# Moving the output projection and LayerNorm moments of the first eight token tiles from the second stage into the attention plan, with re-ordered head shares and key loads

A Trainium2 kernel in raw Bass, reviewed for correctness before it was run.

## The reference

~~~python
import numpy as np
import jax
import jax.numpy as jnp
def _softmax(x, axis=-1):
    return jax.nn.softmax(x, axis=axis)
def _gelu(x):
    return jax.nn.gelu(x, approximate=True)
def _silu(x):
    return jax.nn.silu(x)
def _sigmoid(x):
    return jax.nn.sigmoid(x)
def _layernorm(x, axis=-1, eps=1e-05):
    m = jnp.mean(x, axis=axis, keepdims=True)
    v = jnp.var(x, axis=axis, keepdims=True)
    return (x - m) / jnp.sqrt(v + eps)
def _scatter_add(tgt, idx, src, axis=0):
    return tgt.at[idx].add(src)
def _segment_sum(src, seg, n):
    return jax.ops.segment_sum(src, seg, n)
kernel_name = 'mk_prb_d2_jaxref_r8_dec247'
def setup_inputs(seed: int=0):
    np.random.seed(seed)
    _w = jnp.asarray
    def _L0_attn_setup():
        import jax, jax.numpy as jnp
        import numpy as np
        E2M1_GRID = jnp.array([0.0, 0.5, 1.0, 1.5, 2.0, 3.0, 4.0, 6.0], dtype=jnp.float32)
        E2M1_MIDS = (E2M1_GRID[1:] + E2M1_GRID[:-1]) / 2.0
        FP4_MAX = 6.0
        FP8_E4M3_MAX = 448.0
        def nvfp4_quant_dequant(w):
            O, I = w.shape
            w16 = w.reshape(O, I // 128, 8, 16)
            amax128 = jnp.max(jnp.abs(w16), axis=(-2, -1))
            outer = amax128 / (FP4_MAX * FP8_E4M3_MAX)
            outer = jnp.where(outer > 0, outer, 1.0)
            amax16 = jnp.max(jnp.abs(w16), axis=-1)
            inner = amax16 / FP4_MAX / outer[..., None]
            inner = inner.astype(jnp.float8_e4m3fn).astype(jnp.float32)
            scale = outer[..., None] * inner
            safe = jnp.where(scale > 0, scale, 1.0)[..., None]
            code = w16 / safe
            a = jnp.abs(code)
            idx = jnp.searchsorted(E2M1_MIDS, a)
            q = E2M1_GRID[idx] * jnp.sign(code)
            return (q * scale[..., None]).reshape(O, I)
        key = jax.random.key(seed)
        k0, k1, k2 = jax.random.split(key, 3)
        B, S, H = (2, 256, 256)
        hidden_states = jax.random.normal(k0, (B, S, H), dtype=jnp.float32)
        w_qkv = jax.random.normal(k1, (3 * H, H), dtype=jnp.float32) * 0.023
        w_o = jax.random.normal(k2, (H, H), dtype=jnp.float32) * 0.023
        w_qkv = nvfp4_quant_dequant(w_qkv)
        w_o = nvfp4_quant_dequant(w_o)
        return {'hidden_states': hidden_states, 'w_qkv': w_qkv, 'w_o': w_o}
    _L0_attn_in = _L0_attn_setup()
    def _L0_ffn_setup():
        import jax, jax.numpy as jnp
        import numpy as np
        TOP_K = 2
        key = jax.random.key(seed)
        k0, k1, k2, k3 = jax.random.split(key, 4)
        B, S, D, E, H = (4, 128, 256, 16, 128)
        x = jax.random.normal(k0, (B, S, D), jnp.float32) * 0.02
        Wg = jax.random.normal(k1, (E, D), jnp.float32) * 0.02
        balance_bias = jnp.zeros((E,), jnp.float32)
        W1 = jax.random.normal(k2, (E, D, H), jnp.float32) * 0.02
        W2 = jax.random.normal(k3, (E, H, D), jnp.float32) * 0.02
        return {'x': x, 'Wg': Wg, 'balance_bias': balance_bias, 'W1': W1, 'W2': W2}
    _L0_ffn_in = _L0_ffn_setup()
    def _L1_attn_setup():
        import jax, jax.numpy as jnp
        import numpy as np
        D_MODEL = 256
        key = jax.random.key(seed)
        kx, kw, kb = jax.random.split(key, 3)
        B, T, D = (4, 512, D_MODEL)
        x = jax.random.normal(kx, (B, T, D), dtype=jnp.float32)
        scale = 1.0 / np.sqrt(D)
        W = jax.random.uniform(kw, (D, 3 * D), dtype=jnp.float32, minval=-scale, maxval=scale)
        b = jax.random.uniform(kb, (3 * D,), dtype=jnp.float32, minval=-scale, maxval=scale)
        return {'x': x, 'W': W, 'b': b}
    _L1_attn_in = _L1_attn_setup()
    def _L1_ffn_setup():
        import jax, jax.numpy as jnp
        import numpy as np
        TOP_K = 4
        key = jax.random.key(seed)
        ks = jax.random.split(key, 8)
        B, S, D, E, H, HS = (2, 256, 256, 16, 128, 512)
        scaled = lambda k, shape, fan: jax.random.normal(k, shape, jnp.float32) * fan ** (-0.5)
        return {'x': jax.random.normal(ks[0], (B, S, D), jnp.float32), 'w_router': scaled(ks[1], (D, E), D), 'we1': scaled(ks[2], (E, D, H), D), 'we3': scaled(ks[3], (E, D, H), D), 'we2': scaled(ks[4], (E, H, D), H), 'ws1': scaled(ks[5], (D, HS), D), 'ws3': scaled(ks[6], (D, HS), D), 'ws2': scaled(ks[7], (HS, D), HS)}
    _L1_ffn_in = _L1_ffn_setup()
    _d = {'L0_attn_hidden_states': _L0_attn_in['hidden_states'], 'L0_attn_w_qkv': _L0_attn_in['w_qkv'], 'L0_attn_w_o': _L0_attn_in['w_o'], 'L0_ffn_Wg': _L0_ffn_in['Wg'], 'L0_ffn_balance_bias': _L0_ffn_in['balance_bias'], 'L0_ffn_W1': _L0_ffn_in['W1'], 'L0_ffn_W2': _L0_ffn_in['W2'], 'L1_attn_W': _L1_attn_in['W'], 'L1_attn_b': _L1_attn_in['b'], 'L1_ffn_w_router': _L1_ffn_in['w_router'], 'L1_ffn_we1': _L1_ffn_in['we1'], 'L1_ffn_we3': _L1_ffn_in['we3'], 'L1_ffn_we2': _L1_ffn_in['we2'], 'L1_ffn_ws1': _L1_ffn_in['ws1'], 'L1_ffn_ws3': _L1_ffn_in['ws3'], 'L1_ffn_ws2': _L1_ffn_in['ws2']}
    _x0 = _d['L0_attn_hidden_states']
    _d['L0_attn_hidden_states'] = jax.random.normal(jax.random.fold_in(jax.random.key(seed), 1), (1, 2048, 256), dtype=_x0.dtype)
    del _x0
    return _d
def reference(L0_attn_hidden_states, L0_attn_w_qkv, L0_attn_w_o, L0_ffn_Wg, L0_ffn_balance_bias, L0_ffn_W1, L0_ffn_W2, L1_attn_W, L1_attn_b, L1_ffn_w_router, L1_ffn_we1, L1_ffn_we3, L1_ffn_we2, L1_ffn_ws1, L1_ffn_ws3, L1_ffn_ws2):
    def _L0_attn_ref(hidden_states, w_qkv, w_o):
        import jax, jax.numpy as jnp
        import numpy as np
        E2M1_GRID = jnp.array([0.0, 0.5, 1.0, 1.5, 2.0, 3.0, 4.0, 6.0], dtype=jnp.float32)
        E2M1_MIDS = (E2M1_GRID[1:] + E2M1_GRID[:-1]) / 2.0
        FP4_MAX = 6.0
        FP8_E4M3_MAX = 448.0
        def nvfp4_quant_dequant(w):
            O, I = w.shape
            w16 = w.reshape(O, I // 128, 8, 16)
            amax128 = jnp.max(jnp.abs(w16), axis=(-2, -1))
            outer = amax128 / (FP4_MAX * FP8_E4M3_MAX)
            outer = jnp.where(outer > 0, outer, 1.0)
            amax16 = jnp.max(jnp.abs(w16), axis=-1)
            inner = amax16 / FP4_MAX / outer[..., None]
            inner = inner.astype(jnp.float8_e4m3fn).astype(jnp.float32)
            scale = outer[..., None] * inner
            safe = jnp.where(scale > 0, scale, 1.0)[..., None]
            code = w16 / safe
            a = jnp.abs(code)
            idx = jnp.searchsorted(E2M1_MIDS, a)
            q = E2M1_GRID[idx] * jnp.sign(code)
            return (q * scale[..., None]).reshape(O, I)
        B, S, H = hidden_states.shape
        num_heads = 16
        head_dim = H // num_heads
        qkv = jnp.einsum('bsh,oh->bso', hidden_states, w_qkv)
        qkv = qkv.reshape(B, S, 3, num_heads, head_dim)
        qkv = jnp.transpose(qkv, (2, 0, 3, 1, 4))
        q, k, v = (qkv[0], qkv[1], qkv[2])
        scale = 1.0 / jnp.sqrt(jnp.float32(head_dim))
        scores = jnp.einsum('bhqd,bhkd->bhqk', q, k) * scale
        causal = jnp.tril(jnp.ones((S, S), dtype=bool))
        scores = jnp.where(causal, scores, jnp.finfo(scores.dtype).min)
        probs = jax.nn.softmax(scores, axis=-1)
        attn = jnp.einsum('bhqk,bhkd->bhqd', probs, v)
        attn = jnp.transpose(attn, (0, 2, 1, 3)).reshape(B, S, H)
        return jnp.einsum('bsh,oh->bso', attn, w_o)
    def _L0_ffn_ref(x, Wg, balance_bias, W1, W2):
        import jax, jax.numpy as jnp
        import numpy as np
        TOP_K = 2
        B, S, D = x.shape
        E = Wg.shape[0]
        xf = x.reshape(-1, D)
        T = xf.shape[0]
        gate_logits = xf @ Wg.T
        gate_scores = jax.nn.sigmoid(gate_logits + balance_bias)
        topk_scores, topk_idx = jax.lax.top_k(gate_scores, TOP_K)
        topk_scores = topk_scores / (topk_scores.sum(-1, keepdims=True) + 1e-06)
        combine = jnp.zeros((T, E), xf.dtype).at[jnp.arange(T)[:, None], topk_idx].add(topk_scores)
        h = jax.nn.silu(jnp.einsum('td,edh->teh', xf, W1))
        out = jnp.einsum('teh,te,ehd->td', h, combine, W2)
        return out.reshape(B, S, D)
    def _L1_attn_ref(x, W, b):
        import jax, jax.numpy as jnp
        import numpy as np
        D_MODEL = 256
        qkv = x @ W + b
        q, k, v = jnp.split(qkv, 3, axis=-1)
        qn = q / jnp.linalg.norm(q, axis=1, keepdims=True)
        kn = k / jnp.linalg.norm(k, axis=1, keepdims=True)
        kv = jnp.sum(kn * v, axis=1, keepdims=True)
        return qn * kv
    def _L1_ffn_ref(x, w_router, we1, we3, we2, ws1, ws3, ws2):
        import jax, jax.numpy as jnp
        import numpy as np
        TOP_K = 4
        B, S, D = x.shape
        T = B * S
        E = w_router.shape[1]
        xt = x.reshape(T, D)
        probs = jax.nn.softmax(xt @ w_router, axis=-1)
        top_w, top_i = jax.lax.top_k(probs, TOP_K)
        top_w = top_w / jnp.sum(top_w, axis=-1, keepdims=True)
        cw = jnp.zeros((T, E), xt.dtype).at[jnp.arange(T)[:, None], top_i].add(top_w)
        g = jax.nn.silu(jnp.einsum('td,edh->teh', xt, we1)) * jnp.einsum('td,edh->teh', xt, we3)
        g = g * cw[:, :, None]
        moe_out = jnp.einsum('teh,ehd->td', g, we2)
        shared = jax.nn.silu(xt @ ws1) * (xt @ ws3) @ ws2
        k = TOP_K
        out = shared / (k + 1) + moe_out * (k / (k + 1))
        return out.reshape(B, S, D)
    x = L0_attn_hidden_states
    xn = _layernorm(x, axis=-1)
    x = x + _L0_attn_ref(xn, L0_attn_w_qkv, L0_attn_w_o) + _L0_ffn_ref(xn, L0_ffn_Wg, L0_ffn_balance_bias, L0_ffn_W1, L0_ffn_W2)
    xn = _layernorm(x, axis=-1)
    x = x + _L1_attn_ref(xn, L1_attn_W, L1_attn_b) + _L1_ffn_ref(xn, L1_ffn_w_router, L1_ffn_we1, L1_ffn_we3, L1_ffn_we2, L1_ffn_ws1, L1_ffn_ws3, L1_ffn_ws2)
    return x
_drawn_inputs = setup_inputs
def setup_inputs(seed=0):
    import zlib
    import numpy as np
    out = dict(_drawn_inputs(seed))
    spreads = {'L0_ffn_balance_bias': (0.0, 1.703)}
    factors = {'L0_attn_w_qkv': 4.097,
     'L0_attn_w_o': 4.103,
     'L1_attn_b': 8.0,
     'L0_ffn_Wg': 4.732,
     'L0_ffn_W1': 3.829,
     'L0_ffn_W2': 3.702}
    for name, (base, spread) in spreads.items():
        noise = np.random.default_rng([zlib.crc32(name.encode()), seed]).standard_normal(out[name].shape)
        drawn = base * np.exp(spread * noise) if base else spread * noise
        out[name] = jnp.asarray(drawn.astype(out[name].dtype))
    for name, factor in factors.items():
        out[name] = (out[name] * factor).astype(out[name].dtype)
    return out
~~~

## The kernel before

This version passed the check below.

Parts that the change does not touch are left out, as marked.

~~~python
from contextlib import ExitStack
import concourse.bass as bass
from concourse import mybir
ALU = mybir.AluOpType
ACT = mybir.ActivationFunctionType
F32 = mybir.dt.float32
BF16 = mybir.dt.bfloat16
I32 = mybir.dt.int32
U32 = mybir.dt.uint32
AX_X = mybir.AxisListType.X
P = 128
S = 2048
D = 256
T = S // P
KH = D // P
CH = 512
C = S // CH
TC = CH // P
NH = 16
HD = D // NH
HG = 4
NG = NH // HG
E = 16
HID = 128
HS = 512
# ... lines 26 to 28 left out
EPAD = 8
XW = D + 2
CAP = S + P
YRING = 4
W_PIECES = E // 2 + 1
IN_RANGE = "the routing counts from zero and takes the minimum with E - 1"
ROW_IN_RANGE = "a region holds every token and P rows more, and the minimum with E * CAP is taken"
EPS = 1e-5
NEG = -1e30
PARTS = 3
Q_PART = [0, 0, 0, 1, 1, 2]
K_PART = [0, 1, 2, 0, 1, 0]
TERMS = len(Q_PART)
KROWS = TERMS * HD
MDMA = PARTS
MROWS = KROWS + PARTS
class Steps:
    def __init__(self, eng, sem):
        self.eng, self.sem, self.n = eng, sem, 0
    def __call__(self, instruction):
        instruction.then_inc(self.sem, 1)
        self.n += 1
    def sync(self):
        self.eng.wait_ge(self.sem, self.n)
    def then(self, instruction):
        self(instruction)
        self.sync()
class Memory:
    def __init__(self, nc, ctx):
        self.nc, self.ctx = nc, ctx
    def sb(self, name, shape, dt=F32):
        return self.ctx.enter_context(self.nc.sbuf_tensor(name, shape, dt))
    def ps(self, name, shape, dt=F32):
        return self.ctx.enter_context(self.nc.psum_tensor(name, shape, dt))
    def sem(self, name):
        return self.ctx.enter_context(self.nc.semaphore(name))
    def scratch(self, name, shape, dt=F32):
        return self.nc.dram_tensor(name, shape, dt, kind="Internal").ap()
def inverse_deviation(dve, step, stat, c, std_wanted, std_ready):
    var, std, tmp = stat["var"], stat["std"], stat["tmp"]
    cs = slice(c * TC, (c + 1) * TC)
    dve.wait_ge(std_wanted, c + 1)
    dve.wait_ge(std_ready, c + 1)
    step.then(dve.reciprocal(std[:, cs], std[:, cs]))
# ... lines 73 to 75 left out
    step.then(dve.tensor_tensor(std[:, cs], std[:, cs], tmp[:, cs], ALU.mult))
def normalized(dve, step, x, xn, stat, i):
    step(dve.tensor_scalar(xn[:, i, 0:D], x[:, i, :], stat["mv"][:, i, 0:1], stat["std"][:, i:i + 1],
                           ALU.subtract, ALU.mult))
def norm_stats(dve, step, x, stat, c, std_wanted):
    tiles = range(c * TC, (c + 1) * TC)
    for i in tiles:
# ... lines 83 to 87 left out
    dve.tensor_scalar(stat["var"][:, c * TC:(c + 1) * TC], stat["mv"][:, c * TC:(c + 1) * TC, 1], EPS, None,
                      ALU.add).then_inc(std_wanted, 1)
def norm_apply(dve, step, x, xn, stat, c, std_wanted, std_ready):
    inverse_deviation(dve, step, stat, c, std_wanted, std_ready)
    for i in range(c * TC, (c + 1) * TC):
# ... lines 93 to 202 left out
def chunk_slots(dve, step, r, c, ranks_ready, slots_ready):
# ... lines 204 to 216 left out
    step.then(dve.tensor_reduce(r["slotf"][:, :, cs], r["placed"], AX_X, ALU.add))
    dve.tensor_copy(r["slot"][:, :, cs], r["slotf"][:, :, cs]).then_inc(slots_ready, 1)
def choice_margins(dve, r, margins_ready):
    best = r["best"]
# ... lines 221 to 253 left out
PB = 4
def load_keys(eng, m, g, tokens, done):
    for t in range(TERMS):
        src = m.qk_parts[K_PART[t], D + g * HG * HD:D + (g + 1) * HG * HD, tokens]
# ... lines 258 to 269 left out
CLEAR = 16
TURNED = 16
BLOCKS_BEFORE_ROW = {0: [8], 3: [9], 6: [10], 9: [11], 11: [12], 13: [13], 16: [14, 15]}
def clear(eng, m, buf, first, last, done):
    width = buf.shape[1]
    for at in range(first, last, CLEAR):
# ... lines 276 to 316 left out
TURN_AHEAD = 5
RANKS_AT = 18
FIRST_ROWS = 10
LOAD_AHEAD = 4
PROBS, ROW_BANKS, XS = 6, 3, 4
WEIGHTS_AT = 8
DISPATCH_AT = 12
MOE_START = 56
MOE_SPACE = 4.25
SUM_SPACE = 3
MOE_STEPS = (("x", 0), ("h", 1), ("y", 2))
ROW_COST, TURN_COST, EXP_COST = 0.1, 1.0, 0.2
ACT_LOW, DVE_LOW, LAG, LEAD, PV_LAG = 0.3, 0.8, -3, 4, 4
HOP, DRAIN, SWITCH = 0.035, 0.165, 0.095
SENT, LANDED, MOVED = 1.8, 2.2, 3.6
def row_units(pairs):
# ... lines 333 to 350 left out
    return rows
def row_pace(rows, exps, deadlines, live):
    def row_cost(u):
        return TURN_COST if u[0] in ("turn", "rank") else ROW_COST + len(u[3]) * u[3][0][3] / CH
# ... lines 355 to 365 left out
def attention_plan():
# ... lines 367 to 387 left out
    def run_pe(cost, after, values=False):
# ... lines 389 to 391 left out
        return run("PE", cost, *after) + DRAIN
    def bank():
        return [holder[-ROW_BANKS]] if len(holder) >= ROW_BANKS else []
    def before_exp():
# ... lines 396 to 514 left out
    while True:
# ... lines 516 to 518 left out
        busy = clock["ACT"] - now >= ACT_LOW, clock["DVE"] - now >= DVE_LOW
        late = at["exp"] < len(exps) and upto[at["row"]] < pace[at["exp"]] - LAG
        alone = at["row"] == len(rows) and at["moe"] == len(moe)
        rank = {"exp": 1 if alone else 3 if busy[0] else 0, "pv": 2 if at["exp"] - 2 * at["pv"] < PV_LAG + 1 else 0.2,
                "row": (4 if busy[1] else 1) - 1.5 * late, "moe": 0.5}
        choices = []
        for kind in before:
            after = before[kind]()
            if after is not None:
                wait = max([end[event] for event in after] + [now]) - now
                choices.append(((wait > 0.02, wait if wait > 0.02 else 0, rank[kind]), kind, after))
        if not choices:
            break
        _, kind, after = min(choices, key=lambda choice: choice[0])
        place[kind](after)
    while at["sum"] < len(closing):
        add_sum()
    return plan
SHARE_STEPS = (("gather", 3), ("invert", 13), ("return", 14), ("spread", 17), ("share", 28))
SHARES_FROM, SHARES_SPACE = 290, 2
def with_shares(plan):
    exps = [u for u in plan if u[0] == "exp"]
    due, at, n = [], 0, 0
    for u in plan:
        if u[0] == "exp":
            at += 1
        elif u[0] == "pv":
            g, c, k, _ = exps[2 * u[1]][1:]
            if g % 2 and k == TC * (c + 1) - 1 and n + 1 < len(SHARES):
                assert SHARES[n] == (g // 2, c)
                due += [(max(at + later, SHARES_FROM + SHARES_SPACE * n) if name == "share" else at + later, name, n)
                        for name, later in SHARE_STEPS]
                n += 1
    due.sort(key=lambda step: step[0])
    out, at = [], 0
    for u in plan:
        out.append(u)
        if u[0] == "exp":
            at += 1
            while due and due[0][0] <= at:
                out.append(due.pop(0)[1:])
    return out + [step[1:] for step in due]
SHARES = [(k, c) for k in range(2) for c in range(C)]
NOT_ROWS = ("exp", "pv", "sum", "fetch", *(name for name, _ in SHARE_STEPS))
def divisors_out(eng, m, g, c):
    k, half = g // 2, g % 2
    eng.wait_ge(m.o_copied, g * C + c + 1)
    for h in range(HG):
        eng.dma_start(m.den[k * C + c, (half * HG + h) * CH:(half * HG + h + 1) * CH].unsqueeze(0),
                      m.o_now[32 * h + HD:32 * h + HD + 1, :]).then_inc(m.o_moved, 16)
def heads_home(eng, m, g, c):
    k, half, cs = g // 2, g % 2, slice(c * CH, (c + 1) * CH)
    eng.wait_ge(m.o_copied, g * C + c + 1)
    for h in range(HG):
        home = (half * HG + h) * HD
        eng.dma_start(m.o_t[home:home + HD, 2 * k, cs], m.o_now[32 * h:32 * h + HD, :]).then_inc(m.o_moved, 16)
MOVES, SPREADS = 16 * 2 * HG, 16 * NH // 2
def gather_divisors(eng, m, n):
    k, c = SHARES[n]
    eng.wait_ge(m.o_moved, MOVES * ((2 * k + 1) * C + c + 1))
    eng.dma_start(m.divisor, m.den[n, :].rearrange("(p j) -> p j", p=P)).then_inc(m.o_hops, 16)
# ... lines 580 to 582 left out
def spread_divisors(eng, m, n):
    k, c = SHARES[n]
    eng.wait_ge(m.o_hops, 32 * n + 32)
    for h in range(NH // 2):
        eng.dma_start(m.o_t[h * HD:(h + 1) * HD, 2 * k + 1, c * CH:(c + 1) * CH],
                      m.rec[n, h * CH:(h + 1) * CH].unsqueeze(0).to_broadcast([HD, CH])).then_inc(m.o_spread, 16)
def invert_divisors(dve, m, n):
    dve.wait_ge(m.o_hops, 32 * n + 16)
    dve.reciprocal(m.divisor, m.divisor).then_inc(m.inverted, 1)
def share_heads(dve, m, n):
    k, c = SHARES[n]
    cs = slice(c * CH, (c + 1) * CH)
    dve.wait_ge(m.o_spread, SPREADS * (n + 1))
    dve.tensor_tensor(m.o_t[:, 2 * k, cs], m.o_t[:, 2 * k, cs], m.o_t[:, 2 * k + 1, cs], ALU.mult).then_inc(m.shared, 1)
def stage_first(nc, m, a):
    plan = with_shares(attention_plan())
    exps = [u for u in plan if u[0] == "exp"]
    rows = [u for u in plan if u[0] not in NOT_ROWS]
    turns = [u for u in plan if u[0] == "turn"]
    row_of = {u[0:2]: n for n, u in enumerate(rows) if u[0] in "xhy"}
    rank_at = rows.index(("rank",))
    assert plan[TURNED - 1] == ("turn", 0, 0) and all(u[0] == "max" for u in plan[:TURNED - 1])
    with ExitStack() as ctx:
        l = Memory(nc, ctx)
        qs, ks = m.qs, m.ks
        NPB = PROBS
        probs = l.sb("probs", [P, NPB, 2, CH])
        part_max = [l.sb(f"part_max{b}", [P, HG, TC, C]) for b in range(2)]
        neg_max = l.sb("neg_max", [P, HG * TC])
        max_rest = l.sb("max_rest", [HG * TC, P])
        max_parts = [l.sb(f"max_parts{b}", [HG * TC, PARTS, P], BF16) for b in range(2)]
        XB = XS
# ... lines 615 to 623 left out
        NSM = ROW_BANKS
# ... lines 625 to 656 left out
        rows_in = [l.sem(f"b_rows_in{b}") for b in range(2)]
        st_done, exp_done, pv_done = l.sem("b_st_done"), l.sem("b_exp_done"), l.sem("b_pv_done")
        row_done, row_used = l.sem("b_row_done"), l.sem("b_row_used")
        neg_ready, parts_ready = l.sem("b_neg_ready"), l.sem("b_parts_ready")
        step_sem, pool_sem = l.sem("b_dve"), l.sem("b_pool")
# ... lines 662 to 664 left out
        h_used, hid_ready = l.sem("moe0_h_used"), l.sem("moe0_hid_ready")
        w1_placed = l.sem("moe0_w1_placed")
        masked = l.sem("b_masked")
        gathered = [l.sem(f"moe0_gathered{b}") for b in range(2)]
        summed = l.sem("moe0_summed")
        block = ctx.enter_context(nc.Block(no_gpsimd_drain=True))
        def last_pv(g, c):
            return (max(n for n, u in enumerate(exps) if u[1:3] == (g, c)) + 1) // 2
        def ends_pair(m):
            return exps[2 * m][3] == TC * (exps[2 * m][2] + 1) - 1
        def masked_upto(at):
            return sum(u[3] >= TC * u[2] for u in exps[:at + 1])
        def used(n):
            return sum(u[0] != "h" for u in rows[:n + 1])
        def rows_out(eng, n, c):
            eng.wait_ge(parts_ready, n + 1)
            for part in range(PARTS):
                eng.dma_start(qs[c][KROWS + part:KROWS + part + 1, :, :].rearrange("r h t -> r (h t)"),
                              max_parts[n % 2][:, part, :]).then_inc(rows_in[n % 2], 16)
        @block.sync
        def _(sp):
            for c in range(C):
                sp.dma_start(m.x[:, c * TC:(c + 1) * TC, :],
                             a["x"][0, c * CH:(c + 1) * CH, :].rearrange("(i p) d -> p i d", p=P)).then_inc(x_first[c], 16)
            sp.wait_ge(consts16, 1)
            sp.dma_start(ks[0][KROWS:MROWS, :, :].rearrange("r h (j t) -> r (h j) t", t=P),
                         m.ones16[0:PARTS, :].unsqueeze(1).to_broadcast([PARTS, HG * T, P])).then_inc(ones_in[0], 16)
            for n in range(4 * C):
                c, o = n // 4, n % 4
                sp.wait_ge(low_ready, n + 1)
                sp.dma_start(m.qk_parts[:, o * P:(o + 1) * P, c * CH:(c + 1) * CH].rearrange("r p t -> p r t"),
                             split[:, n % PB, :, :]).then_inc(m.parts_out[n % len(m.parts_out)], 16)
                if c > 0 and o == 1:
                    load_first_group(sp, m, c - 1)
            load_first_group(sp, m, C - 1)
            sp.wait_ge(qk_done, 4 * C)
            sp.dma_start(ks[1][KROWS:MROWS, :, :].rearrange("r h (j t) -> r (h j) t", t=P),
                         m.ones16[0:PARTS, :].unsqueeze(1).to_broadcast([PARTS, HG * T, P])).then_inc(ones_in[1], 16)
            n = 0
            for u in plan:
                if u[0] == "pv" and ends_pair(u[1]):
                    g, c = exps[2 * u[1]][1:3]
                    if g + 1 < NG:
                        sp.wait_ge(pv_done, u[1] + 1)
                        load_queries(sp, m, g + 1, c, q_in[c])
                    if (g, c) != (NG - 1, C - 1):
                        divisors_out(sp, m, g, c)
                        heads_home(sp, m, g, c)
                elif u[0] == "gather":
                    if u[1] == 0:
                        sp.wait_ge(slots_ready, TOP0 + 1)
                        for k in range(KH):
                            sp.dma_start(m.wo[k], a["w_o_t"][k * P:(k + 1) * P, :]).then_inc(m.wo_in, 16)
                    gather_divisors(sp, m, u[1])
                elif u[0] == "return":
                    return_divisors(sp, m, u[1])
                elif u[0] == "spread":
                    spread_divisors(sp, m, u[1])
                elif u[0] == "turn":
                    g, c = u[1:3]
                    if n:
                        rows_out(sp, n, c)
                    n += 1
                    if g + 1 < NG and c == (1 if g == 0 else 2):
                        if g >= 1:
                            sp.wait_ge(pv_done, last_pv(g - 1, C - 1))
                        load_keys(sp, m, g + 1, slice(0, S), k_in[(g + 1) % 2])
                    if (g, c) == (1, 0):
                        clear(sp, m, m.xd1, E * CAP // P, E * CAP // P + 1, m.cleared[1])
            for b in range(2):
                sp.wait_ge(rows_in[b], 16 * MDMA * len(turns) // 2)
        @block.gpsimd
        def _(pool):
            step = Steps(pool, pool_sem)
            step(pool.memset(m.zeros[:, :], 0.0))
            step(pool.memset(m.zero16[:, :], 0.0))
            step(pool.memset(m.ident[:, :], 0.0))
            step.sync()
            pool.memset(m.ones_f[:, :], 1.0).then_inc(zero_ready, 1)
            step(pool.affine_select(out=m.ident[:, :], in_=m.ident[:, :], compare_op=ALU.not_equal, fill=1.0,
# ... lines 745 to 767 left out
            def load(j):
                if j < NT0:
                    if j >= XB:
                        pool.wait_ge(row_done, row_of["x", j - XB] + 1)
                    pool.dma_start(xs[:, j % XB, :], m.xd0[j * P:(j + 1) * P, :]).then_inc(x_in[j % XB], 16)
            experts = {}
            def place_weights(j):
                if j == 0:
                    pool.wait_ge(m.moe0_w_in, 32)
                    pool.wait_ge(slots_ready, TOP0 + 1)
                if j % 8 == 0:
                    loaded = nc.values_load_multi_w_load_instructions(
# ... lines 780 to 782 left out
                if j >= 1:
                    pool.wait_ge(row_done, row_of["h", j - 1] + 1)
                pool.tensor_copy(w1_now[:, :, :], m.w1[:, :, bass.ds(experts.pop(j), 1), :]).then_inc(w1_placed, 1)
            at = 0
            for u in plan:
                if u[0] == "exp":
# ... lines 789 to 800 left out
                    if sent == len(rows_to_send):
                        pool.wait_ge(dispatched, 16 * TOP0 * T)
                        for j in range(3):
                            load(j)
# ... lines 805 to 815 left out
                elif u[0] == "h":
# ... lines 817 to 819 left out
                    if j >= 2:
                        pool.wait_ge(row_done, row_of["y", j - 2] + 1)
                    pool.tensor_tensor(hid_t[:, j % 2, :], h_tanh[:, j % 2, :], h_copy[:, j % 2, :],
                                       ALU.mult).then_inc(hid_ready, 1)
                    if j + 1 < NT0:
                        place_weights(j + 1)
                elif u[0] == "y":
                    j = u[1]
                    pool.wait_ge(row_used, used(row_of["y", j]))
                    pool.dma_start(m.yd0[j * P:(j + 1) * P, :], ys[:, j % XB, :]).then_inc(y_out[j % XB], 16)
                elif u[0] == "fetch":
# ... lines 831 to 834 left out
                    if i >= 2:
                        pool.wait_ge(summed, (i - 1) * TOP0)
                    pool.wait_ge(exp_done, at)
                    pool.indirect_dma_start(out=yg[:, i % 2, k, :], out_offset=None, in_=m.yd0,
# ... lines 839 to 841 left out
        def _(act):
            def copy_output(at):
                g, c = exps[at][1:3]
                act.wait_ge(pv_done, (at + 1) // 2)
                if (g, c) != (0, 0):
                    act.wait_ge(m.o_moved, MOVES * (g * C + c))
# ... lines 848 to 853 left out
            def root(c):
                act.wait_ge(std_wanted, c + 1)
                act.activation(stat["std"][:, c * TC:(c + 1) * TC], stat["var"][:, c * TC:(c + 1) * TC],
                               ACT.Sqrt).then_inc(std_ready, 1)
# ... lines 858 to 866 left out
            def exp_of_gate(c):
                cs = slice(c * TC, (c + 1) * TC)
                act.wait_ge(logit_ready, c + 1)
                act.activation(scores[:, cs, :], scores[:, cs, :], ACT.Exp, scale=-1.0).then_inc(exp_ready, 1)
            def high(n):
                act.wait_ge(qk_done, n + 1)
# ... lines 873 to 913 left out
            for u in plan:
                if u[0] == "exp":
# ... lines 916 to 924 left out
                    if at >= NPB:
                        act.wait_ge(pv_done, (at - NPB) // 2 + 1)
                    act.activation(probs[:, at % NPB, :, off:CH], ps_st[at % 2][:, :, off:CH], ACT.Exp,
                                   scale=HD ** -0.5).then_inc(exp_done, 1)
# ... lines 929 to 931 left out
                elif u[0] == "h":
                    j = u[1]
                    act.wait_ge(row_done, row_of["h", j] + 1)
                    if j >= 2:
                        act.wait_ge(hid_ready, j - 1)
                    bank = ps_row[row_of["h", j] % NSM]
                    act.activation(h_tanh[:, j % 2, :], bank[:, 0:P], ACT.Tanh, scale=0.5)
                    act.copy(h_copy[:, j % 2, :], bank[:, 0:P]).then_inc(h_used, 1)
        @block.vector
        def _(dve):
# ... lines 942 to 1005 left out
            for u in plan:
                if u[0] in ("exp", "fetch"):
                    if n > rank_at:
                        next(routing, None)
                        next(routing, None)
                    continue
                if u[0] == "invert":
                    invert_divisors(dve, m, u[1])
                    continue
                if u[0] == "share":
                    share_heads(dve, m, u[1])
                    continue
                if u[0] in ("pv", "gather", "return", "spread"):
                    continue
                if u[0] == "sum":
                    i = u[1]
                    dve.wait_ge(gathered[i % 2], 16 * TOP0 * (i // 2 + 1))
                    for k in range(TOP0):
                        dve.scalar_tensor_tensor(m.x[:, i, :], yg[:, i % 2, k, :], m.r["weight"][:, i, k:k + 1],
                                                 m.x[:, i, :], ALU.mult, ALU.add).then_inc(summed, 1)
                        dve.wait_ge(summed, i * TOP0 + k + 1)
                    continue
                n += 1
                before_row(n)
                if u[0] == "h":
                    continue
                if u[0] == "rank":
                    next(routing)
                    continue
                dve.wait_ge(row_done, n + 1)
                bank = ps_row[n % NSM]
                if u[0] == "x":
                    dve.tensor_copy(xs_t[:, u[1] % 2, :, :],
                                    bank[:, 0:D].rearrange("p (k t) -> p k t", k=KH)).then_inc(row_used, 1)
                elif u[0] == "y":
                    j = u[1]
                    if j >= XB:
                        dve.wait_ge(y_out[j % XB], 16 * (j // XB))
                    dve.tensor_copy(ys[:, j % XB, :], bank[:, 0:D]).then_inc(row_used, 1)
                elif u[0] == "max":
                    g, c, pieces = u[1:]
                    h, i, j, w = pieces[0]
                    k = len(pieces)
                    if reduced >= 2:
                        dve.wait_ge(neg_ready, reduced - 1)
                    dve.tensor_reduce(part_max[reduced % 2][:, h:h + k, i, j:j + 1],
                                      bank[:, 0:k * w].rearrange("p (h w) -> p h w", h=k),
                                      AX_X, ALU.max).then_inc(row_used, 1)
                    after = [v for v in rows[n + 1:] if v[0] == "max"][:1]
                    if not after or after[0][1:3] != (g, c):
                        dve.wait_ge(row_used, used(n))
                        dve.tensor_reduce(neg_max[:, :], part_max[reduced % 2][:, :, :, 0:c + 1].rearrange("p h i j -> p (h i) j"),
                                          AX_X, ALU.max, negate=True).then_inc(neg_ready, 1)
                        reduced += 1
                else:
# ... lines 1061 to 1064 left out
                    step.then(dve.tensor_copy(parts[:, 0, :], turned_ps))
                    dve.tensor_tensor(max_rest[:, :], turned_ps, parts[:, 0, :], ALU.subtract).then_inc(row_used, 1)
                    dve.wait_ge(row_used, used(n))
                    step.then(dve.tensor_copy(parts[:, 1, :], max_rest[:, :]))
                    dve.tensor_tensor(parts[:, 2, :], max_rest[:, :], parts[:, 1, :],
# ... lines 1070 to 1073 left out
        def _(pe):
# ... lines 1075 to 1077 left out
            def parts_there(g, c):
# ... lines 1079 to 1085 left out
                if c == 0:
                    pe.wait_ge(k_in[g % 2], 16 * TERMS * ((g + 1) // 2))
            def values():
                at = state["pv"]
# ... lines 1090 to 1100 left out
                for q in range(HG):
                    mm = pe.matmul(ps_o[32 * q:32 * q + HD + 1, off:CH], m.v_all[:, k, g * HG + q, :],
                                   probs[:, (at + q // 2) % NPB, q % 2, off:CH], start=False,
                                   stop=(k == TC * (c + 1) - 1), tile_position=(0, 32 * q))
                mm.then_inc(pv_done, 1)
                state["pv"] += 2
            def bank_free(n):
                if n < NSM:
                    return
# ... lines 1110 to 1112 left out
                else:
                    pe.wait_ge(row_used, used(n - NSM))
            def turn_tokens(c):
                pe.wait_ge(xn_ready, c + 1)
# ... lines 1117 to 1153 left out
            for u in plan:
# ... lines 1155 to 1182 left out
                bank = ps_row[n % NSM]
                if u[0] == "max":
                    g, c, pieces = u[1:]
                    parts_there(g, c)
                    bank_free(n)
                    for at, (h, i, j, w) in enumerate(pieces):
                        cols = bank[:, at * w:(at + 1) * w]
                        mm = pe.matmul(cols, qs[c][0:KROWS, h, i * P:(i + 1) * P],
                                       ks[g % 2][0:KROWS, h, j * CH:j * CH + w], start=True, stop=(j < c))
                        if j == c:
                            mm = pe.matmul(cols[:, w - P:w], m.ident16[:, :], m.mask16[:, :],
                                           start=False, stop=True)
                elif u[0] == "rank":
                    bank_free(n)
                    mm = route_ranks(pe, r, masks_ready)
                elif u[0] == "turn":
                    bank_free(n)
                    pe.wait_ge(neg_ready, state["turn"] + 1)
                    state["turn"] += 1
                    mm = pe.transpose(bank[0:HG * TC, 0:P], neg_max[:, :], m.ident[:, :])
                elif u[0] == "x":
                    j = u[1]
                    if j == 0:
                        pe.wait_ge(m.moe0_w_in, 32)
                    if j % 8 == 0:
                        loaded = nc.values_load_multi_w_load_instructions(
                            m.r["tile_e"][0:1, EPAD + j:EPAD + j + 8], engines=[mybir.EngineType.PE], min_val=0,
                            max_val=E - 1, skip_runtime_bounds_check_because=IN_RANGE)[1]
                        experts.update({j + n: e for n, e in enumerate(loaded)})
                    bank_free(n)
                    pe.wait_ge(x_in[j % XB], 16 * (j // XB + 1))
                    for k in range(KH):
                        mm = pe.transpose(bank[:, k * P:(k + 1) * P], xs[:, j % XB, k * P:(k + 1) * P], m.ident[:, :])
                elif u[0] == "h":
                    j = u[1]
                    bank_free(n)
                    pe.wait_ge(row_used, used(row_of["x", j]))
                    pe.wait_ge(w1_placed, j + 1)
                    for k in range(KH):
# ... lines 1222 to 1230 left out
def rolled(eng, lag, tiles, unroll, tick, ahead=lambda j: None):
# ... lines 1232 to 1241 left out
    for j in range(stop, tiles + lag):
        if j % unroll == 0:
            ahead(j)
        tick(j, j % unroll)
def shared_tail(pe, m, bank, i):
    cols = bank[:, i % 2 * D:(i % 2 + 1) * D]
    for s in range(HS // P):
# ... lines 1249 to 1252 left out
def stage_experts(nc, m, out):
    tiles, top, xd, yd = NT1, TOP1, m.xd1, m.yd1
    W1 = 2 * HID
    U = YRING
    BODY = 16
    with ExitStack() as ctx:
# ... lines 1259 to 1393 left out
        def _(pool):
# ... lines 1395 to 1397 left out
            for j in range(tiles + 3):
                if j < tiles:
                    pool.wait_ge(x_in[j % U], 16 * (j // U + 1))
                    pool.tensor_scalar(home[:, j:j + 1], xs[:, j % U, D + 1:XW], ring[:, j % U:j % U + 1], None,
                                       ALU.max).then_inc(home_ready, 1)
                k = j - 3
                if k >= 0:
# ... lines 1405 to 1444 left out
TAIL_FIRST, TAIL_BEFORE = 6, 14
ROOT_BEFORE = 7
def stage_second(nc, m, a):
    with ExitStack() as ctx:
        l = Memory(nc, ctx)
        DP = D + 1
# ... lines 1451 to 1479 left out
        W = TC * E
# ... lines 1481 to 1566 left out
        def _(act):
            def root_of(c):
                act.wait_ge(std_wanted, c + 1)
                act.activation(stat["std"][:, c * TC:(c + 1) * TC], stat["var"][:, c * TC:(c + 1) * TC],
                               ACT.Sqrt).then_inc(std_ready, 1)
# ... lines 1572 to 1575 left out
            def normalize(i):
                act.activation(xn[:, i, 0:D], m.x[:, i, :], ACT.Identity, bias=shift[:, i:i + 1],
                               scale=stat["std"][:, i:i + 1]).then_inc(xn_ready, 1)
            heads_home(act, m, NG - 1, C - 1)
            for c in range(C):
# ... lines 1581 to 1601 left out
        def _(dve):
            step = Steps(dve, step_sem)
            def statistics(j):
                dve.wait_ge(added, j + 1)
                dve.bn_stats(stat["bn"][:, j, :], m.x[:, j, :]).then_inc(bn_ready, 1)
            def aggregates(j):
                dve.wait_ge(bn_ready, j + 1)
                dve.bn_aggr(stat["mv"][:, j, :], stat["bn"][:, j, :]).then_inc(mv_ready, 1)
            def variances(c):
                cs = slice(c * TC, (c + 1) * TC)
                dve.wait_ge(mv_ready, (c + 1) * TC)
                dve.tensor_scalar(stat["var"][:, cs], stat["mv"][:, cs, 1], EPS, None, ALU.add).then_inc(std_wanted, 1)
            def shifts(c):
                cs = slice(c * TC, (c + 1) * TC)
                dve.scalar_tensor_tensor(shift[:, cs], stat["mv"][:, cs, 0], -1.0, stat["std"][:, cs], ALU.mult,
                                         ALU.mult).then_inc(shift_ready, 1)
            def project(i):
                dve.wait_ge(w_done, i + 1)
                dve.tensor_tensor(m.x[:, i, :], ps_w[i % 2], m.x[:, i, :], ALU.add).then_inc(added, 1)
            def tile(i):
                first = i // TC * TC
                project(i)
# ... lines 1624 to 1632 left out
            def scales(c):
                inverse_deviation(dve, step, stat, c, std_wanted, std_ready)
                shifts(c)
            def best_of(c):
                dve.wait_ge(l_done, (c + 1) * TC)
                chunk_best(dve, step, r, c, ps_l[c], masks_ready)
            def slots_of(c):
                chunk_slots(dve, step, r, c, ranks_ready, slots_ready)
            last = len(SHARES) - 1
            step(dve.tensor_copy(inside[:, :, :], m.within[:, :].rearrange("p (e i) -> p e i", i=T)[:, :, 0:TC + 1]))
            step(dve.memset(m.tile_row[:, :], 0))
            step(dve.tensor_scalar(given[:, 0, :, 0], m.iota_f[:, 0:E], float(CAP), None, ALU.mult))
            for i in range(0, 5):
                tile(i)
            scales(0)
            for i in range(5, 8):
                tile(i)
            invert_divisors(dve, m, last)
            tile(8)
            scales(1)
            tile(9)
            best_of(0)
            tile(10)
            share_heads(dve, m, last)
            slots_of(0)
            tile(11)
            tile(12)
            scales(2)
            tile(13)
            best_of(1)
            tile(14)
            tile(15)
            slots_of(1)
            scales(3)
            best_of(2)
            slots_of(2)
            best_of(3)
            step.sync()
            choice_margins(dve, r, logit_ready)
            slots_of(3)
# ... lines 1673 to 1717 left out
            def weighted():
# ... lines 1719 to 1721 left out
                dve.sem_inc(wq_ready, 1)
            def moved(first, last):
                step.then(dve.tensor_tensor(m.x[:, first:last, :], m.x[:, first:last, :],
                                            bq[:, :].unsqueeze(1).to_broadcast([P, last - first, D]), ALU.add))
# ... lines 1726 to 1764 left out
        def _(pe):
# ... lines 1766 to 1779 left out
                    mm.then_inc(l_done, 1)
            def ranks(c):
                chunk_ranks(pe, r, c, masks_ready).then_inc(ranks_ready, 1)
            def add_gram(tiles):
                for i in tiles:
                    for k in range(KH):
                        mm = pe.matmul(ps_g[k], xn[:, i, k * P:(k + 1) * P], xn[:, i, 0:DP],
                                       start=(i == 0), stop=(i == T - 1))
                return mm
            def project(tiles):
                for i in tiles:
                    pe.wait_ge(m.shared, C + i // TC + 1)
                    if i >= 2:
                        pe.wait_ge(added, i - 1)
                    for k in range(KH):
                        mm = pe.matmul(ps_w[i % 2], m.o_t[:, 2 * k, i * P:(i + 1) * P], m.wo[k],
                                       start=(k == 0), stop=(k == KH - 1))
                    mm.then_inc(w_done, 1)
            pe.wait_ge(m.wo_in, 16 * KH)
            project(range(0, 7))
            turn(range(0, 2))
            project(range(7, 8))
            turn(range(2, 4))
            project(range(8, 10))
            pe.wait_ge(w_in, 32)
            pe.wait_ge(ones_ready, 1)
            score(range(0, 4))
            project(range(10, 11))
            add_gram(range(0, 2))
            turn(range(4, 6))
            ranks(0)
            add_gram(range(2, 3))
            turn(range(6, 8))
            project(range(11, 12))
            score(range(4, 8))
            project(range(12, 13))
            add_gram(range(3, 4))
            project(range(13, 14))
            add_gram(range(4, 5))
            project(range(14, 15))
            turn(range(8, 10))
            add_gram(range(5, 6))
            project(range(15, 16))
            turn(range(10, 12))
            ranks(1)
            score(range(8, 12))
            add_gram(range(6, 10))
            turn(range(12, 14))
            ranks(2)
            turn(range(14, 16))
            add_gram(range(10, 12))
            pe.wait_ge(added, T)
            score(range(12, 16))
            add_gram(range(12, 16)).then_inc(gram_done, 1)
            ranks(3)
            pe.wait_ge(s_in, 32)
            def shared(n):
                c, s = units[n]
                if n >= 2:
# ... lines 1839 to 1923 left out
def kernel(L0_attn_hidden_states, L0_attn_w_qkv, L0_attn_w_o, L0_ffn_Wg, L0_ffn_balance_bias, L0_ffn_W1, L0_ffn_W2,
# ... lines 1925 to 1940 left out
    a = {name: nc.dram_tensor(f"in_{name}", v.shape, mybir.dt.from_np(v.dtype), kind="ExternalInput").ap()
         for name, v in arrays.items()}
    out = nc.dram_tensor("out", (1, S, D), F32, kind="ExternalOutput").ap()
# ... lines 1944 to 1947 left out
~~~

## The change

The output projection of token tiles 0 to 7, its residual add and the LayerNorm statistics for those tiles now run inside the first stage's plan. They use the rotating `ps_row` banks while the last exponentials keep ScalarE busy. Shares are re-ordered through `SHARES_AT` so that the heads of chunks 0 and 1 are divided first. The second stage then projects only tiles 8 to 15, pre-loads its counters by `BEFORE_LAST`, and can begin turning and normalizing chunk 0 at once.

~~~diff
--- before.py
+++ after.py
@@ -534,9 +534,12 @@
     while at["sum"] < len(closing):
         add_sum()
     return plan
 SHARE_STEPS = (("gather", 3), ("invert", 13), ("return", 14), ("spread", 17), ("share", 28))
-SHARES_FROM, SHARES_SPACE = 290, 2
+SHARES_AT = {0: 290, 4: 291, 1: 293, 5: 294, 2: 306, 3: 308, 6: 312}
+PROJECT_AT = (297, 299, 301, 303, 305, 307, 309, 311)
+MOMENTS_AT = (306, 313)
+BEFORE_LAST = len(PROJECT_AT)
 def with_shares(plan):
     exps = [u for u in plan if u[0] == "exp"]
     due, at, n = [], 0, 0
     for u in plan:
@@ -545,11 +548,12 @@
         elif u[0] == "pv":
             g, c, k, _ = exps[2 * u[1]][1:]
             if g % 2 and k == TC * (c + 1) - 1 and n + 1 < len(SHARES):
                 assert SHARES[n] == (g // 2, c)
-                due += [(max(at + later, SHARES_FROM + SHARES_SPACE * n) if name == "share" else at + later, name, n)
+                due += [(max(at + later, SHARES_AT[n]) if name == "share" else at + later, name, n)
                         for name, later in SHARE_STEPS]
                 n += 1
+    due += [(at, "project", i) for i, at in enumerate(PROJECT_AT)] + [(at, "moments", c) for c, at in enumerate(MOMENTS_AT)]
     due.sort(key=lambda step: step[0])
     out, at = [], 0
     for u in plan:
         out.append(u)
@@ -558,9 +562,9 @@
             while due and due[0][0] <= at:
                 out.append(due.pop(0)[1:])
     return out + [step[1:] for step in due]
 SHARES = [(k, c) for k in range(2) for c in range(C)]
-NOT_ROWS = ("exp", "pv", "sum", "fetch", *(name for name, _ in SHARE_STEPS))
+NOT_ROWS = ("exp", "pv", "sum", "fetch", "moments", *(name for name, _ in SHARE_STEPS))
 def divisors_out(eng, m, g, c):
     k, half = g // 2, g % 2
     eng.wait_ge(m.o_copied, g * C + c + 1)
     for h in range(HG):
@@ -598,9 +602,9 @@
     plan = with_shares(attention_plan())
     exps = [u for u in plan if u[0] == "exp"]
     rows = [u for u in plan if u[0] not in NOT_ROWS]
     turns = [u for u in plan if u[0] == "turn"]
-    row_of = {u[0:2]: n for n, u in enumerate(rows) if u[0] in "xhy"}
+    row_of = {u[0:2]: n for n, u in enumerate(rows) if u[0] in ("x", "h", "y", "project")}
     rank_at = rows.index(("rank",))
     assert plan[TURNED - 1] == ("turn", 0, 0) and all(u[0] == "max" for u in plan[:TURNED - 1])
     with ExitStack() as ctx:
         l = Memory(nc, ctx)
@@ -673,8 +677,11 @@
         def ends_pair(m):
             return exps[2 * m][3] == TC * (exps[2 * m][2] + 1) - 1
         def masked_upto(at):
             return sum(u[3] >= TC * u[2] for u in exps[:at + 1])
+        def shares_upto(c):
+            order = [u[1] for u in plan if u[0] == "share"]
+            return 1 + max(order.index(SHARES.index((k, c))) for k in range(2))
         def used(n):
             return sum(u[0] != "h" for u in rows[:n + 1])
         def rows_out(eng, n, c):
             eng.wait_ge(parts_ready, n + 1)
@@ -695,8 +702,12 @@
                 sp.dma_start(m.qk_parts[:, o * P:(o + 1) * P, c * CH:(c + 1) * CH].rearrange("r p t -> p r t"),
                              split[:, n % PB, :, :]).then_inc(m.parts_out[n % len(m.parts_out)], 16)
                 if c > 0 and o == 1:
                     load_first_group(sp, m, c - 1)
+            def keys_of(g):
+                if g >= 2:
+                    sp.wait_ge(pv_done, last_pv(g - 2, C - 1))
+                load_keys(sp, m, g, slice(0, S), k_in[g % 2])
             load_first_group(sp, m, C - 1)
             sp.wait_ge(qk_done, 4 * C)
             sp.dma_start(ks[1][KROWS:MROWS, :, :].rearrange("r h (j t) -> r (h j) t", t=P),
                          m.ones16[0:PARTS, :].unsqueeze(1).to_broadcast([PARTS, HG * T, P])).then_inc(ones_in[1], 16)
@@ -719,17 +730,17 @@
                 elif u[0] == "return":
                     return_divisors(sp, m, u[1])
                 elif u[0] == "spread":
                     spread_divisors(sp, m, u[1])
+                    if SHARES[u[1]] == (0, 1):
+                        keys_of(2)
                 elif u[0] == "turn":
                     g, c = u[1:3]
                     if n:
                         rows_out(sp, n, c)
                     n += 1
-                    if g + 1 < NG and c == (1 if g == 0 else 2):
-                        if g >= 1:
-                            sp.wait_ge(pv_done, last_pv(g - 1, C - 1))
-                        load_keys(sp, m, g + 1, slice(0, S), k_in[(g + 1) % 2])
+                    if (g, c) in ((0, 1), (2, 2)):
+                        keys_of(g + 1)
                     if (g, c) == (1, 0):
                         clear(sp, m, m.xd1, E * CAP // P, E * CAP // P + 1, m.cleared[1])
             for b in range(2):
                 sp.wait_ge(rows_in[b], 16 * MDMA * len(turns) // 2)
@@ -1016,8 +1027,19 @@
                     share_heads(dve, m, u[1])
                     continue
                 if u[0] in ("pv", "gather", "return", "spread"):
                     continue
+                if u[0] == "moments":
+                    cs = slice(u[1] * TC, (u[1] + 1) * TC)
+                    dve.wait_ge(row_used, used(row_of["project", u[1] * TC + TC - 1]))
+                    for i in range(cs.start, cs.stop):
+                        step(dve.bn_stats(m.stat["bn"][:, i, :], m.x[:, i, :]))
+                    step.sync()
+                    for i in range(cs.start, cs.stop):
+                        step(dve.bn_aggr(m.stat["mv"][:, i, :], m.stat["bn"][:, i, :]))
+                    step.sync()
+                    step(dve.tensor_scalar(m.stat["var"][:, cs], m.stat["mv"][:, cs, 1], EPS, None, ALU.add))
+                    continue
                 if u[0] == "sum":
                     i = u[1]
                     dve.wait_ge(gathered[i % 2], 16 * TOP0 * (i // 2 + 1))
                     for k in range(TOP0):
@@ -1033,9 +1055,13 @@
                     next(routing)
                     continue
                 dve.wait_ge(row_done, n + 1)
                 bank = ps_row[n % NSM]
-                if u[0] == "x":
+                if u[0] == "project":
+                    i = u[1]
+                    dve.wait_ge(summed, (i + 1) * TOP0)
+                    dve.tensor_tensor(m.x[:, i, :], bank[:, 0:D], m.x[:, i, :], ALU.add).then_inc(row_used, 1)
+                elif u[0] == "x":
                     dve.tensor_copy(xs_t[:, u[1] % 2, :, :],
                                     bank[:, 0:D].rearrange("p (k t) -> p k t", k=KH)).then_inc(row_used, 1)
                 elif u[0] == "y":
                     j = u[1]
@@ -1199,8 +1225,16 @@
                     bank_free(n)
                     pe.wait_ge(neg_ready, state["turn"] + 1)
                     state["turn"] += 1
                     mm = pe.transpose(bank[0:HG * TC, 0:P], neg_max[:, :], m.ident[:, :])
+                elif u[0] == "project":
+                    i = u[1]
+                    bank_free(n)
+                    pe.wait_ge(m.wo_in, 16 * KH)
+                    pe.wait_ge(m.shared, shares_upto(i // TC))
+                    for k in range(KH):
+                        mm = pe.matmul(bank[:, 0:D], m.o_t[:, 2 * k, i * P:(i + 1) * P], m.wo[k],
+                                       start=(k == 0), stop=(k == KH - 1))
                 elif u[0] == "x":
                     j = u[1]
                     if j == 0:
                         pe.wait_ge(m.moe0_w_in, 32)
@@ -1641,19 +1675,19 @@
             last = len(SHARES) - 1
             step(dve.tensor_copy(inside[:, :, :], m.within[:, :].rearrange("p (e i) -> p e i", i=T)[:, :, 0:TC + 1]))
             step(dve.memset(m.tile_row[:, :], 0))
             step(dve.tensor_scalar(given[:, 0, :, 0], m.iota_f[:, 0:E], float(CAP), None, ALU.mult))
-            for i in range(0, 5):
-                tile(i)
+            dve.sem_inc(added, BEFORE_LAST)
+            dve.sem_inc(bn_ready, BEFORE_LAST)
+            dve.sem_inc(mv_ready, BEFORE_LAST)
+            dve.sem_inc(std_wanted, BEFORE_LAST // TC)
             scales(0)
-            for i in range(5, 8):
-                tile(i)
-            invert_divisors(dve, m, last)
             tile(8)
             scales(1)
             tile(9)
+            tile(10)
+            invert_divisors(dve, m, last)
             best_of(0)
-            tile(10)
             share_heads(dve, m, last)
             slots_of(0)
             tile(11)
             tile(12)
@@ -1788,25 +1822,22 @@
                 return mm
             def project(tiles):
                 for i in tiles:
                     pe.wait_ge(m.shared, C + i // TC + 1)
-                    if i >= 2:
+                    if i >= BEFORE_LAST + 2:
                         pe.wait_ge(added, i - 1)
                     for k in range(KH):
                         mm = pe.matmul(ps_w[i % 2], m.o_t[:, 2 * k, i * P:(i + 1) * P], m.wo[k],
                                        start=(k == 0), stop=(k == KH - 1))
                     mm.then_inc(w_done, 1)
-            pe.wait_ge(m.wo_in, 16 * KH)
-            project(range(0, 7))
+            project(range(8, 10))
             turn(range(0, 2))
-            project(range(7, 8))
+            project(range(10, 11))
             turn(range(2, 4))
-            project(range(8, 10))
             pe.wait_ge(w_in, 32)
             pe.wait_ge(ones_ready, 1)
+            add_gram(range(0, 2))
             score(range(0, 4))
-            project(range(10, 11))
-            add_gram(range(0, 2))
             turn(range(4, 6))
             ranks(0)
             add_gram(range(2, 3))
             turn(range(6, 8))
~~~

## The check

The check is the build for the chip, then a run in the instruction-level simulator with its race detector on. The run must end, and the outputs must be finite and agree with the reference within bounds. The ways it can end:

A. it passes
B. a data race: two accesses to the same memory (SBUF, PSUM or DRAM) that nothing orders, a PSUM bank conflict among them
C. a semaphore race: a wait that different increments can meet, or an increment or clear that is not ordered with a wait and can change what the wait sees
D. deadlock or hang: instructions wait on each other for ever, whether the build finds the cycle, the simulator stops, or the run times out
E. NaN or inf turns up in an output or on the way
F. wrong values: finite, but they differ from the reference by more than the check allows
G. a read of memory that was never written or still holds another tile's data, or an access out of bounds
H. the build refuses the kernel: no space, an operand or instruction that the hardware rules do not allow, or a check of the builder such as low-precision accumulation
I. the chip stops the program with an error

## The review, before the run

**Second-stage counters (least trust).** The second stage numbers its tiles absolutely, 0 to 15, so skipping the projection and statistics of eight tiles means every per-tile semaphore that those steps raise must have its waits shifted or start at eight.
- VectorE does this for four: `dve.sem_inc(added, BEFORE_LAST)`, the same for `bn_ready` and `mv_ready`, and `dve.sem_inc(std_wanted, BEFORE_LAST // TC)`.
- The fifth is `w_done`. TensorE raises it once per projected tile (`mm.then_inc(w_done, 1)`), and VectorE's `project(i)` still reads `dve.wait_ge(w_done, i + 1)`. That function lies between two hunks whose line offset is 34 on both sides, so it is unchanged.
- Nothing in the change adds 8 to `w_done`. The first-stage projections signal `row_done`.

With numbers: TensorE's calls are now `project(range(8, 10))`, `range(10, 11)`, then 11, 12, 13, 14 and 15. That is eight tiles, so `w_done` can never exceed 8. VectorE's first call is `tile(8)`, which waits for `w_done >= 9`.

TensorE projects tiles 8 and 9 (`w_done` = 2) and reaches `project(10)`, where `if i >= BEFORE_LAST + 2` makes it wait for `added >= 9`. `added` is 8 from the `sem_inc`, and only VectorE's tile 8 would raise it. Each engine waits for the other. Even without that second wait, 9 is out of reach. The old code had 16 increments against waits up to 16.

**`ps_w` reuse.** Tiles 8 and 9 are the first users of the two banks, so starting the `added` wait at tile 10 is right. `added >= i - 1` means tile i-2 is done, given the pre-load.

**Share order.** `SHARES_AT` aims for 0, 4, 1, 5, 2, 3, 6. The first stage's `shares_upto` takes positions from the actual plan, so chunk 0 waits for both its head halves, and so does chunk 1. In the second stage, `C + i // TC + 1` gives 7 for tiles 8 to 11, which is every planned share, and 8 for tiles 12 to 15. Both are safe. Gathers, inversions, returns and spreads keep their order, so the `o_hops` counts still match.

**Project rows.** "project" is outside `NOT_ROWS`, so both engines count it in `n`, `row_done` and `used`. Bank reuse goes through `bank_free(n)`. VectorE reads after `row_done, n + 1` and raises `row_used`. The output uses 256 of a bank's 512 fp32 columns, and the group opens with `start=(k == 0)`.

**Sum before project.** `dve.wait_ge(summed, (i + 1) * TOP0)` waits on VectorE's own increments, so sum i must come earlier in the plan. Expert work starts near exp 56 at 4.25 per tile and sums are 3 apart, so sum 7 should fall around 295 against project 7 at 311. This is plausible, but the generator is not shown. A miss would also be a hang.

**Moments.** The wait on `row_used` covers all four projects of the chunk. `bn_stats`, `bn_aggr` and the `var` write have syncs between them. The final `var` write is only counted, so its ScalarE reader in the second stage relies on the block boundary and on later VectorE work. `m.stat` is presumably the same object as the second stage's `stat`.

**Keys.** `keys_of(2)` now follows the spread of share (0, 1), near exp 126, still behind `pv_done` of group 0's last chunk. Group 2 should first need those keys before exp 128. The loads of groups 1 and 3 are unchanged.

**`wo`.** The first-stage projections wait for `m.wo_in`, so dropping that wait from the second stage is safe.

**Numerics.** The order of each tile's residual adds does not change, and they stay in fp32.

Chances: A 3%, B 2%, C 1%, D 91%, E 0.5%, F 1%, G 0.5%, H 1%, I 0%.

Forecast: D

## The result

The version deadlocked.

~~~text
DeadlockException: Deadlock detected!
simulate(): machine quiescent with 27 timeline(s) still parked — deadlock:
  core 0 I-10542: parked on SemWait { wait: SyncWait { sync_type: semaphore, id: 115, ant_name: Some("o_inverted"), wait_mode: sem_ge_imm, wait_value: Some(8), wait_reg: None }, receive_overhead_ns: 0 }
  core 0 I-10719: parked on SemWait { wait: SyncWait { sync_type: semaphore, id: 225, ant_name: Some("e_slots_ready"), wait_mode: sem_ge_imm, wait_value: Some(1), wait_reg: None }, receive_overhead_ns: 35 }
  core 0 I-10722: parked on DeviceAcquire { device: Engine { engine: Pool, component: WAIT_STAGE }, role: OTHER, parts: DeviceParts { mask: 65535, mode: 0 } }
  core 0 I-11023: parked on SemWait { wait: SyncWait { sync_type: semaphore, id: 218, ant_name: Some("e_t_done"), wait_mode: sem_ge_imm, wait_value: Some(3), wait_reg: None }, receive_overhead_ns: 8 }
  core 0 I-11025: parked on DeviceAcquire { device: Engine { engine: Activation, component: WAIT_STAGE }, role: OTHER, parts: DeviceParts { mask: 65535, mode: 0 } }
  core 0 I-11027: parked on DeviceAcquire { device: Engine { engine: Activation, component: WAIT_STAGE }, role: OTHER, parts: DeviceParts { mask: 65535, mode: 0 } }
  core 0 I-11029: parked on DeviceAcquire { device: Engine { engine: Activation, component: WAIT_STAGE }, role: OTHER, parts: DeviceParts { mask: 65535, mode: 0 } }
  core 0 I-11030: parked on DeviceAcquire { device: Engine { engine: Activation, component: WAIT_STAGE }, role: OTHER, parts: DeviceParts { mask: 65535, mode: 0 } }
  core 0 I-11032: parked on DeviceAcquire { device: Engine { engine: Activation, component: WAIT_STAGE }, role: OTHER, parts: DeviceParts { mask: 65535, mode: 0 } }
  core 0 I-11033: parked on DeviceAcquire { device: Engine { engine: Activation, component: WAIT_STAGE }, role: OTHER, parts: DeviceParts { mask: 65535, mode: 0 } }
  core 0 I-11035: parked on DeviceAcquire { device: Engine { engine: Activation, component: WAIT_STAGE }, role: OTHER, parts: DeviceParts { mask: 65535, mode: 0 } }
  core 0 I-11036: parked on DeviceAcquire { device: Engine { engine: Activation, component: WAIT_STAGE }, role: OTHER, parts: DeviceParts { mask: 65535, mode: 0 } }
  core 0 I-11044: parked on DeviceAcquire { device: Engine { engine: Activation, component: ISSUE_QUEUE }, role: OTHER, parts: DeviceParts { mask: 65535, mode: 0 } }
  core 0 I-11147: parked on SemWait { wait: SyncWait { sync_type: semaphore, id: 200, ant_name: Some("c_w_done"), wait_mode: sem_ge_imm,
~~~

## The repair

A later version passed the same check. Against the failing version:

~~~diff
--- before.py
+++ after.py
@@ -1644,19 +1644,19 @@
             def variances(c):
                 cs = slice(c * TC, (c + 1) * TC)
                 dve.wait_ge(mv_ready, (c + 1) * TC)
                 dve.tensor_scalar(stat["var"][:, cs], stat["mv"][:, cs, 1], EPS, None, ALU.add).then_inc(std_wanted, 1)
             def shifts(c):
                 cs = slice(c * TC, (c + 1) * TC)
                 dve.scalar_tensor_tensor(shift[:, cs], stat["mv"][:, cs, 0], -1.0, stat["std"][:, cs], ALU.mult,
                                          ALU.mult).then_inc(shift_ready, 1)
             def project(i):
-                dve.wait_ge(w_done, i + 1)
+                dve.wait_ge(w_done, i + 1 - BEFORE_LAST)
                 dve.tensor_tensor(m.x[:, i, :], ps_w[i % 2], m.x[:, i, :], ALU.add).then_inc(added, 1)
             def tile(i):
                 first = i // TC * TC
                 project(i)
                 if i > first:
                     statistics(i - 1)
                 if i > first + 1:
                     aggregates(i - 2)
                 if i == first + TC - 1:
~~~

## Why

The fault is a pair that the change left out of step. TensorE signals each projected tile of the second stage with `mm.then_inc(w_done, 1)`. VectorE consumes it in its own `project(i)` with `dve.wait_ge(w_done, i + 1)`, where `i` is the absolute tile number.

Before the change, TensorE projected tiles 0 to 15 there, which made 16 increments against waits of 1 to 16. The change moves tiles 0 to 7 into the first stage. There they are rows of the plan, signalled through `row_done` and `row_used`, and `w_done` is not touched. TensorE's remaining second-stage calls are `project(range(8, 10))`, `project(range(10, 11))`, then 11, 12, 13, 14 and 15. That is eight increments, while VectorE's waits still run from 9 to 16.

The change pre-loads four counters on VectorE: `added`, `bn_ready`, `mv_ready` by `BEFORE_LAST` (8), and `std_wanted` by 2. In the lines shown VectorE itself raises all four. `w_done` is raised by TensorE, and it received neither a pre-load nor a shifted wait.

In code order on VectorE: the set-up steps, the four `sem_inc` calls, `scales(0)`, then `tile(8)`. That tile's first action is the wait for `w_done` to reach 9. VectorE stops there. `tile(10)`, `invert_divisors(dve, m, last)`, `best_of(0)`, `share_heads(dve, m, last)` and `slots_of(0)` all come later.

In code order on TensorE: tiles 8 and 9, which bring `w_done` to 2, then `turn(range(0, 2))`, then `project(range(10, 11))`. Tile 10 meets `pe.wait_ge(added, i - 1)`, a wait for 9. `added` holds 8 from the pre-load, and the ninth increment is the add in VectorE's tile 8. So VectorE waits for TensorE to raise `w_done`, and TensorE waits behind VectorE for `added`. The second wait is not needed for the hang: eight increments can never make 9.

The message fits.
- The last line printed is a wait on `c_w_done`. Its value is cut off; the code gives 9.
- `o_inverted` at 8 is the inversion of the last share, which stands after `tile(10)`.
- `e_slots_ready` at 1 fits `slots_of(0)`, also behind the stop.
- `e_t_done` at 3 fits a TensorE that finished `turn(range(0, 2))` and never reached `turn(range(2, 4))`. The body of `turn` is left out, so this is an inference.

The repair changes one line: `dve.wait_ge(w_done, i + 1 - BEFORE_LAST)`. Tile 8 now waits for 1 and tile 15 for 8. TensorE projects in ascending order, so each wait names the increment of its own tile. The ordering between the matmul and the read of `ps_w[i % 2]` is restored, so this is a cure and does not merely silence the check. The other lines of that diff are context.

Since that version passed with nothing else altered, the other parts of the change were not at fault in this run: the new share order, `keys_of`, the "moments" steps, the "project" rows and the wait on `summed`.

The evidence does not settle where TensorE was parked, because its entry is not among the printed ones.

## On a chip

It would hang on a chip too: VectorE would wait for a ninth increment of a semaphore that the program raises only eight times. This rests on the code's counts and on the Trainium skill page "Debugging Trainium Hangs", which names unsatisfiable semaphore waits as a cause of kernel-level hangs; no chip run is shown.

## The review in hindsight

The review was right in both letter and cause. The deciding step was to list the semaphores that the removed tiles used to raise and that are counted by absolute tile or chunk number, tick off the four that `sem_inc` raises, and find the fifth: "Nothing in the change adds 8 to `w_done`." It then counted TensorE's remaining `project` calls and set eight increments against VectorE's first wait for 9.

It also checked that VectorE's `project(i)` was untouched by comparing hunk offsets. Equal offsets alone would not rule out a one-line replacement, but no hunk of the change covers that function, and the repair's diff shows that line as it was.

One small omission: it takes TensorE from tiles 8 and 9 straight to `project(10)` and skips `turn(range(0, 2))`, which stands between them. The `e_t_done` wait for 3 suggests that this turn did finish, so the conclusion does not change.

## What to carry to other kernels

When a loop that counts by absolute index loses its first trips, list every semaphore that the removed trips raised and whose wait is computed from that index, on every engine. A wait on something raised elsewhere, such as `pe.wait_ge(m.shared, C + i // TC + 1)`, is not on this list and must not be shifted with the others. For each one, check that either the count is pre-loaded or the wait is shifted by the number of increments removed. Include the semaphores raised by the other engine: here the four counters raised by VectorE were pre-loaded, and the one raised by TensorE was not. Comparing the total of increments with the largest wait, 8 against 16, exposes the fault without any reasoning about timing.
